# Attention output bias moved from the row loads of the FFN phase to an accumulating DMA into the stored residual rows

A Trainium2 kernel in raw Bass, reviewed for correctness before it was run.

## The reference

~~~python
import numpy as np
import jax
import jax.numpy as jnp
def _softmax(x, axis=-1):
    return jax.nn.softmax(x, axis=axis)
def _gelu(x):
    return jax.nn.gelu(x, approximate=True)
def _silu(x):
    return jax.nn.silu(x)
def _sigmoid(x):
    return jax.nn.sigmoid(x)
def _layernorm(x, axis=-1, eps=1e-05):
    m = jnp.mean(x, axis=axis, keepdims=True)
    v = jnp.var(x, axis=axis, keepdims=True)
    return (x - m) / jnp.sqrt(v + eps)
def _scatter_add(tgt, idx, src, axis=0):
    return tgt.at[idx].add(src)
def _segment_sum(src, seg, n):
    return jax.ops.segment_sum(src, seg, n)
kernel_name = 'mk_xattn_ffn_d1_seqx_r2_a729a8'
def setup_inputs(seed: int=0):
    np.random.seed(seed)
    _w = jnp.asarray
    def _rec_inputs():
        import jax
        import jax.numpy as jnp
        _rk = jax.random.key(seed)
        x = 7.22e-05 + 1 * jax.random.normal(jax.random.fold_in(_rk, 1), (8, 1024, 512), jnp.float32)
        _lenS = 1024 - jax.random.randint(jax.random.fold_in(_rk, 7), (8,), 0, max(1, 1024 // 4) + 1, jnp.int32)
        _lenS2 = 64 - jax.random.randint(jax.random.fold_in(_rk, 8), (8,), 0, max(1, 64 // 4) + 1, jnp.int32)
        _ctx_768P = jax.random.normal(jax.random.fold_in(_rk, 11), (8, 16, 384), jnp.float32)
        _ctx_768c = jax.random.dirichlet(jax.random.fold_in(_rk, 511), 0.3 * jnp.ones((16,), jnp.float32), (8, 64))
        _ctx_768t = jnp.einsum('bsk,bkd->bsd', _ctx_768c, _ctx_768P)
        _ctx_768t = _ctx_768t * jax.lax.rsqrt(jnp.mean(jnp.square(_ctx_768t)) + 1e-12) * 0.953939
        ctx_768 = -0.000191848 + 0.999787 * (_ctx_768t + 0.3 * jax.random.normal(jax.random.fold_in(_rk, 611), (8, 64, 384), jnp.float32))
        return (x, ctx_768)
    x, ctx_768 = _rec_inputs()
    def _L0_xattn_setup():
        import jax, jax.numpy as jnp
        import numpy as np
        NUM_HEADS = 16
        CLAMP = 10000.0
        key = jax.random.key(seed)
        ks = jax.random.split(key, 8)
        B, Nq, Nkv, Cq, Ckv = (4, 1024, 1024, 512, 384)
        s_q = 1.0 / np.sqrt(Cq)
        s_kv = 1.0 / np.sqrt(Ckv)
        return {'query': jax.random.normal(ks[0], (B, Nq, Cq), jnp.float32), 'key_value': jax.random.normal(ks[1], (B, Nkv, Ckv), jnp.float32), 'Wq': jax.random.normal(ks[2], (Cq, Cq), jnp.float32) * s_q, 'bq': jnp.zeros((Cq,), jnp.float32), 'Wk': jax.random.normal(ks[3], (Ckv, Cq), jnp.float32) * s_kv, 'bk': jnp.zeros((Cq,), jnp.float32), 'Wv': jax.random.normal(ks[4], (Ckv, Cq), jnp.float32) * s_kv, 'bv': jnp.zeros((Cq,), jnp.float32), 'Wo': jax.random.normal(ks[5], (Cq, Cq), jnp.float32) * s_q, 'bo': jnp.zeros((Cq,), jnp.float32)}
    _L0_xattn_all = _L0_xattn_setup()
    _L0_xattn_in = {k: v for k, v in _L0_xattn_all.items() if k in ('Wq', 'bq', 'Wk', 'bk', 'Wv', 'bv', 'Wo', 'bo')}
    del _L0_xattn_all
    def _L0_ffn_setup():
        import jax, jax.numpy as jnp
        import numpy as np
        B, S, D_MODEL, D_FF = (4, 1024, 512, 2048)
        def _quantum_transform(hidden, theta, w_real, w_imag):
            imag = w_imag * jnp.sin(theta + hidden * 0.1)
            quantum_phase = jnp.cos(theta) * w_real + jnp.sin(theta) * w_imag
            return hidden + quantum_phase * imag * 0.1
        key = jax.random.key(seed)
        ks = jax.random.split(key, 8)
        return {'x': jax.random.normal(ks[0], (B, S, D_MODEL), dtype=jnp.float32), 'W1': jax.random.normal(ks[1], (D_MODEL, D_FF), dtype=jnp.float32) * (1.0 / np.sqrt(D_MODEL)), 'b1': jnp.zeros((D_FF,), dtype=jnp.float32), 'quantum_phases': jax.random.normal(ks[2], (D_FF,), dtype=jnp.float32) * (2.0 * np.pi), 'quantum_weights_real': jax.random.normal(ks[3], (D_FF,), dtype=jnp.float32) * 0.1, 'quantum_weights_imag': jax.random.normal(ks[4], (D_FF,), dtype=jnp.float32) * 0.1, 'W2': jax.random.normal(ks[5], (D_FF, D_MODEL), dtype=jnp.float32) * (1.0 / np.sqrt(D_FF)), 'b2': jnp.zeros((D_MODEL,), dtype=jnp.float32)}
    _L0_ffn_all = _L0_ffn_setup()
    _L0_ffn_in = {k: v for k, v in _L0_ffn_all.items() if k in ('W1', 'b1', 'quantum_phases', 'quantum_weights_real', 'quantum_weights_imag', 'W2', 'b2')}
    del _L0_ffn_all
    return {'x': x, 'ctx_768': ctx_768, 'L0_xattn_Wq': _L0_xattn_in['Wq'], 'L0_xattn_bq': _L0_xattn_in['bq'], 'L0_xattn_Wk': _L0_xattn_in['Wk'], 'L0_xattn_bk': _L0_xattn_in['bk'], 'L0_xattn_Wv': _L0_xattn_in['Wv'], 'L0_xattn_bv': _L0_xattn_in['bv'], 'L0_xattn_Wo': _L0_xattn_in['Wo'], 'L0_xattn_bo': _L0_xattn_in['bo'], 'L0_ffn_W1': _L0_ffn_in['W1'], 'L0_ffn_b1': _L0_ffn_in['b1'], 'L0_ffn_quantum_phases': _L0_ffn_in['quantum_phases'], 'L0_ffn_quantum_weights_real': _L0_ffn_in['quantum_weights_real'], 'L0_ffn_quantum_weights_imag': _L0_ffn_in['quantum_weights_imag'], 'L0_ffn_W2': _L0_ffn_in['W2'], 'L0_ffn_b2': _L0_ffn_in['b2']}
def reference(x, ctx_768, L0_xattn_Wq, L0_xattn_bq, L0_xattn_Wk, L0_xattn_bk, L0_xattn_Wv, L0_xattn_bv, L0_xattn_Wo, L0_xattn_bo, L0_ffn_W1, L0_ffn_b1, L0_ffn_quantum_phases, L0_ffn_quantum_weights_real, L0_ffn_quantum_weights_imag, L0_ffn_W2, L0_ffn_b2):
    import jax
    import jax.numpy as jnp
    def _L0_xattn_ref(query, key_value, Wq, bq, Wk, bk, Wv, bv, Wo, bo):
        import jax, jax.numpy as jnp
        import numpy as np
        NUM_HEADS = 16
        CLAMP = 10000.0
        B, Nq, Cq = query.shape
        Nkv = key_value.shape[1]
        H = NUM_HEADS
        D = Cq // H
        scale = D ** (-0.5)
        q = (query @ Wq + bq).reshape(B, Nq, H, D).transpose(0, 2, 1, 3)
        k = (key_value @ Wk + bk).reshape(B, Nkv, H, D).transpose(0, 2, 1, 3)
        v = (key_value @ Wv + bv).reshape(B, Nkv, H, D).transpose(0, 2, 1, 3)
        attn = jnp.einsum('bhqd,bhkd->bhqk', q, k) * scale
        attn = jnp.clip(attn, -CLAMP, CLAMP)
        attn = jax.nn.softmax(attn, axis=-1)
        attn = jnp.where(jnp.any(jnp.isnan(attn)), jnp.asarray(1.0 / Nkv, attn.dtype), attn)
        x = jnp.einsum('bhqk,bhkd->bqhd', attn, v).reshape(B, Nq, Cq)
        return x @ Wo + bo
    def _L0_ffn_ref(x, W1, b1, quantum_phases, quantum_weights_real, quantum_weights_imag, W2, b2):
        import jax, jax.numpy as jnp
        import numpy as np
        B, S, D_MODEL, D_FF = (4, 1024, 512, 2048)
        def _quantum_transform(hidden, theta, w_real, w_imag):
            imag = w_imag * jnp.sin(theta + hidden * 0.1)
            quantum_phase = jnp.cos(theta) * w_real + jnp.sin(theta) * w_imag
            return hidden + quantum_phase * imag * 0.1
        hidden = jnp.einsum('bsd,df->bsf', x, W1) + b1
        q = _quantum_transform(hidden, quantum_phases, quantum_weights_real, quantum_weights_imag)
        act = jax.nn.relu(q)
        return jnp.einsum('bsf,fd->bsd', act, W2) + b2
    x = x + _L0_xattn_ref(_layernorm(x, axis=-1), ctx_768, L0_xattn_Wq, L0_xattn_bq, L0_xattn_Wk, L0_xattn_bk, L0_xattn_Wv, L0_xattn_bv, L0_xattn_Wo, L0_xattn_bo)
    x = x + _L0_ffn_ref(_layernorm(x, axis=-1), L0_ffn_W1, L0_ffn_b1, L0_ffn_quantum_phases, L0_ffn_quantum_weights_real, L0_ffn_quantum_weights_imag, L0_ffn_W2, L0_ffn_b2)
    return x
_drawn_inputs = setup_inputs
def setup_inputs(seed=0):
    import zlib
    import numpy as np
    out = dict(_drawn_inputs(seed))
    spreads = {'L0_xattn_bq': (0.0, 0.385),
     'L0_xattn_bk': (0.0, 2.0),
     'L0_xattn_bv': (0.0, 0.1),
     'L0_xattn_bo': (0.0, 0.1),
     'L0_ffn_b1': (0.0, 0.1),
     'L0_ffn_b2': (0.0, 0.1)}
    factors = {'L0_ffn_quantum_phases': 8.0,
     'L0_ffn_quantum_weights_real': 42.361,
     'L0_ffn_quantum_weights_imag': 8.0}
    for name, (base, spread) in spreads.items():
        noise = np.random.default_rng([zlib.crc32(name.encode()), seed]).standard_normal(out[name].shape)
        drawn = base * np.exp(spread * noise) if base else spread * noise
        out[name] = jnp.asarray(drawn.astype(out[name].dtype))
    for name, factor in factors.items():
        out[name] = (out[name] * factor).astype(out[name].dtype)
    return out
~~~

## The kernel before

This version passed the check below.

Parts that the change does not touch are left out, as marked.

~~~python
from contextlib import ExitStack
import math
import numpy as np
import concourse.bass as bass
from concourse import mybir
F32 = mybir.dt.float32
F32R = mybir.dt.float32r
I32 = mybir.dt.int32
ALU = mybir.AluOpType
ACT = mybir.ActivationFunctionType
AX_X = mybir.AxisListType.X
P = 128
BANKS, BANK = 8, 512
B, N, C = 8, 1024, 512
HEADS, KEYS, CK = 16, 64, 384
FF = 2048
D = C // HEADS
SCALE = float(D) ** -0.5
CLAMP = 10000.0
EPS = 1e-5
TOK = 512
TILES = B * N // TOK
TPB = N // TOK
NB = TOK // P
KC = C // P
KK = CK // P
HG = P // D
GROUPS = TILES * KC
GB = TPB * KC
SG = HG * KEYS
PAIRS = HG // 2
FC = FF // P
HALF1 = FC // 2
FP = FC // 2
FFN_PAIRS = TILES // 2
PLAIN = 2
STEPS_F = (FFN_PAIRS - 1) * FP
PRODUCTS = ("P1", "P6", "P4", "P2", "P5", "P7", "P3")
NP = len(PRODUCTS)
OPERANDS = ("B11", "B21", "T1", "T2", "T4", "T3", "B22")
MOVING = {"P1": "B11", "P2": "B21", "P3": "B22", "P4": "T4", "P5": "T1", "P6": "T2", "P7": "T3"}
BANK_OF = {"P1": 0, "P2": 0, "P6": 1, "P7": 1, "P5": 2, "P3": 2, "P4": 3}
OPENS = ("P1", "P6", "P5", "P4")
OPERAND_SUMS = ("T1", "T2", "T4", "T3")
# ... lines 45 to 47 left out
ROUND = 1.5 * 2.0 ** 23
TWO_PI = 2.0 * math.pi
SIN_SCALE = 6.283185
PI_DOWN = 3.1415925
PI_A = 6.28125
PI_B = float(np.float32(np.round((TWO_PI - PI_A) * 2.0 ** 20) / 2.0 ** 20))
PI_C = TWO_PI - PI_A - PI_B
LAG_A = 2
LAG_B = 3
SCORE_BUFS = 3
STAGE = 2
LATE_STAGE = STAGE + NB
ACTS = LAG_B + 1
XBUFS = 2
O_BUFS = 7
STEPS_A = GROUPS + LAG_A + NB
SWEPT = FC - 2
XT_AT = (1, 2, 6, 8, 9, 10, 11)
FIRST_XT_AT = (24, 25, 29, 30, 31)
FIRST_SUMS_AT = (28, 29, 30, 31)
T_SUMS_AT = (4, 5, 7, 8)
SUMS_AT, SUMS_EACH = 2, 3
GUARDED = TILES - 2
CONSTS = 5
WARM = 30, 2
PAR_REDUCED = 19
S_BANKS = NB * SG // BANK
TURNED = 2
# ... lines 76 to 89 left out
LAST_Y_BANKS = (5, 4, 7, 6, 5, 4)
XT0_BANKS = (3, 4, 6, 7)
K_BANKS, K_STEPS = (2, 3, 7, 5), (None, None, None, 1)
V_BANKS, V_STEPS = (2, 6, 2, 6), (0, 0, 1, 3)
K_SPLIT_STEPS = (None, None, 0, 1)
V_SPLIT_STEPS, V_LO_STEPS = (0, 1, 2, 5), (1, 2, 4, 6)
WO_STEPS = (3, 4, 5, 5)
WO_BY_POOL = (1, 3)
WARM_BANK = 1
# ... lines 99 to 107 left out
def xattn_ffn(nc, x, ctxt, wq, bq, wk, bk, wv, bv, wo, bo, w1, b1, phases, w_real, w_imag,
# ... lines 109 to 113 left out
    with stack:
        def sem(name):
            return stack.enter_context(nc.semaphore(name))
        def sems(name, n):
            return [sem(f"{name}{i}") for i in range(n)]
        def sbuf(where, name, shape, dt=F32):
            return where.enter_context(nc.sbuf_tensor(name, shape, dt))
# ... lines 121 to 213 left out
        psum = stack.enter_context(nc.psum_tensor("psum", [P, BANKS, BANK], F32))
# ... lines 215 to 232 left out
        par_step = sem("par_step")
        x_in = sems("x_in", XBUFS)
        first_in = sems("first_in", NB)
        res_in, x1_stored = sems("res_in", NB), sems("x1_stored", NB)
        out_stored, last_stored = sems("out_stored", XBUFS), sem("last_stored")
        weights_in = sems("weights_in", W1_SLOTS)
        wq_in, wo_in, w1_in = weights_in[:KC], weights_in[KC:], weights_in
        stage_in = sems("stage_in", STAGE) + kt_stored
        w_hi_done, w_lo_done = sem("w_hi_done"), sem("w_lo_done")
        stats_done, eps_done, rstd_done, xn_done = (sem(n) for n in ("stats_done", "eps_done", "rstd_done", "xn_done"))
        stats_raw, shift_rows_done = sem("stats_raw"), sem("shift_rows_done")
        q_full_done, halves_done = sem("q_full_done"), sem("halves_done")
        x1_whole = sem("x1_whole")
        xt_psum, xt_hi_done, xt_lo_done = sem("xt_psum"), sem("xt_hi_done"), sem("xt_lo_done")
        q_psum, q_hi_done, q_lo_done = sem("q_psum"), sem("q_hi_done"), sem("q_lo_done")
        s_psum, clip_done, square_done = sem("s_psum"), sem("clip_done"), sem("square_done")
        top_done, shift_done, exp_done = sem("top_done"), sem("shift_done"), sem("exp_done")
        total_done, inv_done, prob_done = sem("total_done"), sem("inv_done"), sem("prob_done")
        pt_psum, pt_hi_done, pt_lo_done = sem("pt_psum"), sem("pt_hi_done"), sem("pt_lo_done")
# ... lines 252 to 261 left out
        sin_done, wave_done = sem("sin_done"), sem("wave_done")
        act_hi_done, act_lo_done = sem("act_hi_done"), sem("act_lo_done")
        f_psum, rows_psum, y2_done = sem("f_psum"), sem("rows_psum"), sem("y2_done")
        w2_stored, parts_stored, sums_stored = sems("w2_stored", W2_SLOTS), sems("parts_stored", 2), sems("sums_stored", 2)
        sum_raw_in, sums_done, sum_hi_done, sum_lo_done = sems("sum_raw_in", 2), sem("sums_done"), sem("sum_hi_done"), sem("sum_lo_done")
        t_done, xo_hi_done, xo_lo_done = sem("t_done"), sem("xo_hi_done"), sem("xo_lo_done")
        acc_in, acc_biased, b2_biased = sems("acc_in", 2), sem("acc_biased"), sem("b2_biased")
        rows_added, out_added = sems("rows_added", 2), sems("out_added", 2)
        SPLIT0 = 2 * KC
        ffn_chunks = [("w1", f) for f in range(HALF1)]
        for f in range(FC):
            ffn_chunks += [("w2", f)] + [("w1", HALF1 + f)] * (f < FC - HALF1)
        FFN_CHUNKS = len(ffn_chunks)
        w1_split = {f: SPLIT0 + n + 1 for n, (kind, f) in enumerate(ffn_chunks) if kind == "w1"}
# ... lines 276 to 301 left out
        def pair_summed(j):
            p, rest = divmod(j - SUMS_AT, SUMS_EACH)
            return p if 0 <= p < FP and not rest else None
        def x_loads(T):
            return 16 * ((T + 1) // XBUFS - (T >= TILES and T % XBUFS == 0))
        def stats_blocks(i):
            if i < 2:
                return i + 1, range(NB)
            t, n = divmod(i, KC)
            return t + 2, half_blocks(n) if t and n < 2 and t + 2 < TILES else range(0)
        def scaled_tile(i):
            T = i // KC + 2
            return 1 if i == 1 else T if i % KC == KC - 1 and T < TILES else None
        def half_rows(part):
            return slice(part * NB // 2, (part + 1) * NB // 2)
        def by_pair(row):
            return row.rearrange("p (g c) -> p g c", g=2)
        def half_blocks(part):
            return range(part * NB // 2, (part + 1) * NB // 2)
        SQ = 32
        moved_out = turn_dram.rearrange("h b j a y -> h a j b y")
        moved_in = turn_dram.rearrange("h b j a y -> h (b j) (a y)").rearrange("h p (q x) -> h p q x", q=KC * NB)
        kt_squares = kt[:].bitcast(F32).rearrange("p g s c -> p (g s c)")
        def rows_to_turn(T, half):
            return x_sb[T % XBUFS][:, 2 * half:2 * half + 2, :].rearrange("p n (k b j) -> p k b n j", k=KC, b=NB)
        def kt_turned(half):
            return kt_squares[:, half * 2 * C:(half + 1) * 2 * C].rearrange("p (b k n j) -> p k b n j", b=NB, k=KC, n=2)
# ... lines 329 to 338 left out
        TURNED_TILES = TILES - TURNED
# ... lines 340 to 346 left out
        PLACE = {"B11": raw_operand("B11"), "B21": raw_operand("B21"), "B12": raw_operand("B12"),
# ... lines 348 to 358 left out
        def chain_at(i, kind):
            return PLAIN * FC + 4 * i + kind
        def first_half(T, c):
            return 2 * FC * T + c
        def second_half(T, c):
            return 2 * FC * T + FC + c
        def plain_hid(j):
            return p1_sb[:] if j % 3 == 2 else hid[:, j % 3, :]
        def turned_at(T):
            return TURNED_TILES + T - 1
        def whole_rows(T, half):
            return NB + 2 * (T - 1) + half + 1
        def plain_events():
            order = []
            for j in range(PLAIN * FC):
                t, f = divmod(j, FC)
                order.append(("chunk", j))
                if f >= LAG_B:
# ... lines 377 to 407 left out
        def _(sp):
# ... lines 409 to 414 left out
            def load_x(t):
                if t >= XBUFS:
                    sp.wait_ge(xt_lo_done, KC * (t - XBUFS + 1))
                sp.dma_start(x_sb[t % XBUFS][:], x_rows[t]).then_inc(x_in[t % XBUFS], 16)
            def carry_out(T, half):
                sp.wait_ge(a_turned, 2 * (T - TURNED) + half + 1)
# ... lines 421 to 473 left out
            for blk in range(NB):
                sp.dma_start(x_sb[0][:, blk, :], x_rows[0][:, blk, :]).then_inc(first_in[blk], 16)
            sp.dma_start(ctxt_sb[:], ctxt.rearrange("(k p) n -> p k n", p=P)).then_inc(ctx_in, 16)
            sp.dma_start(wk_sb[:], wk.rearrange("(k p) c -> p k c", p=P)).then_inc(kw_in, 16)
# ... lines 478 to 497 left out
            for n in range(STAGE):
                load_chunk(n)
            sp.dma_start(bo_row[:], bo.partition_broadcast(P)).then_inc(bo_in, 16)
            load_x(3)
            store_values(2)
# ... lines 503 to 509 left out
            for n in range(TILES * NB):
# ... lines 511 to 529 left out
                sp.wait_ge(y_done, n + 1)
                sp.dma_start(x1_rows[t][:, blk, :], res[:, blk, :]).then_inc(x1_stored[blk], 16)
                if 0 < n < TILES * NB - NB + 1:
                    t1, blk1 = divmod(n + NB - 1, NB)
                    sp.wait_ge(x1_stored[blk1], 16 * t1)
                    sp.dma_start(res[:, blk1, :], x_rows[t1][:, blk1, :]).then_inc(res_in[blk1], 16)
                if blk == NB - 1 and t < HALF1:
                    load_chunk(STAGE + t)
                if blk == NB - 1 and HALF1 <= t < HALF1 + 2 * len(W1_PARTS):
                    store_part(0, t - HALF1)
                if n == NB * GUARDED + 1:
                    sp.wait_ge(guard_done, 1)
                    sp.wait_ge(xt_lo_done, KC * TILES)
                    for blk1 in range(NB):
                        sp.dma_start(x_sb[0][:, blk1, :], x1_rows[0][:, blk1, :]).then_inc(first_in[blk1], 16)
                    sp.dma_start(x_sb[1][:], x1_rows[1]).then_inc(x_in[1], 16)
            def rows_out(T, half):
                w = turned_at(T)
                sp.wait_ge(a_turned, 2 * w + half + 1)
# ... lines 549 to 590 left out
            def load_rows(T):
                if T == PLAIN:
                    sp.wait_ge(xt_psum, KC * (TURNED + 1))
                elif T == PLAIN + 1:
                    sp.wait_ge(xt_lo_done, KC * (TILES + 2))
                else:
                    sp.wait_ge(xo_lo_done, NP * (T // 2 - 2) + (NP if T % 2 else OPERANDS.index("T4") + 1))
                if T >= GUARDED:
                    sp.wait_ge(last_done, 2)
                    for blk in range(NB):
                        sp.wait_ge(x1_stored[blk], 16 * TILES)
                sp.dma_start(x_sb[T % 2][:], x1_rows[T]).then_inc(x_in[T % 2], 16)
            def load_acc(T):
                if T >= 2:
                    sp.wait_ge(out_stored[T % 2], 16 * (T // 2))
                elif T == 1:
                    sp.wait_ge(w_lo_done, SPLIT0 + FFN_CHUNKS)
                sp.dma_start(acc[:, T % 2], x1_rows[T]).then_inc(acc_in[T % 2], 16)
            def store_acc(T):
                sp.wait_ge(y2_done, NB * (T + 1))
                sp.dma_start(out_rows[T], acc[:, T % 2]).then_inc(out_stored[T % 2], 16)
            load_rows(2)
            sp.wait_ge(last_done, 2)
            for blk in range(NB):
                sp.wait_ge(x1_stored[blk], 16 * TILES)
            for n in later_chunks(1):
                load_chunk(n)
            for j in range(PLAIN * FC):
                for n in later_chunks(j + 2):
                    load_chunk(n)
                if j >= FC:
                    load_w2(j)
                if j == 2:
                    sp.dma_start(b2_row[:], b2.partition_broadcast(P)).then_inc(b2_in, 16)
                    load_acc(0)
                if 1 <= j <= FC:
# ... lines 627 to 698 left out
        def _(pool):
# ... lines 700 to 719 left out
                pool.tensor_tensor(v_parts[:, :, 1, :], by_pair(v_sb[:, n, :]), v_parts[:, :, 0, :].bitcast(F32), ALU.subtract)\
                    .then_inc(vn_lo_done, 1)
            def q_to_lo(i):
                pool.wait_ge(q_hi_done, i + 1)
                pool.tensor_tensor(q_lo[:, i % 2, :], q_full[:], q_hi[:, i % 2, :].bitcast(F32), ALU.subtract)\
                    .then_inc(q_lo_done, 1)
            def add_first_bias(n):
                pool.wait_ge(first_in[n], 32)
                if n == 0:
                    pool.wait_ge(bo_in, 16)
                pool.tensor_tensor(x_sb[0][:, n, :], x_sb[0][:, n, :], bo_row[:], ALU.add).then_inc(x1_whole, 1)
            def add_row_bias(T, half):
                blocks = slice(half * NB // 2, (half + 1) * NB // 2)
                pool.wait_ge(x_in[T % 2], x_loads(TILES + T))
                rows = x_sb[T % 2][:, blocks, :]
                pool.tensor_tensor(rows, rows, bo_row[:].unsqueeze(1).to_broadcast([P, NB // 2, C]), ALU.add)\
                    .then_inc(x1_whole, 1)
            rsqrt(0)
            def reduce_phase(dst, src, tmp, part, done):
                pool.tensor_scalar(tmp, src, 1.0 / TWO_PI, ROUND, ALU.mult, ALU.add).then_inc(par_step, 1)
                pool.wait_ge(par_step, done + 1)
                pool.tensor_scalar(tmp, tmp, ROUND, None, ALU.subtract).then_inc(par_step, 1)
                pool.wait_ge(par_step, done + 2)
                for n, two_pi_part in enumerate((PI_A, PI_B, PI_C)):
                    pool.tensor_scalar(part, tmp, -two_pi_part, None, ALU.mult).then_inc(par_step, 1)
                    pool.wait_ge(par_step, done + 3 + 2 * n)
                    pool.tensor_tensor(dst, dst if n else src, part, ALU.add).then_inc(par_step, 1)
                    pool.wait_ge(par_step, done + 4 + 2 * n)
            pool.wait_ge(par_in, 64)
            reduce_phase(red[:, 1, :], par[:, 0, :], red[:, 0, :], red[:, 5, :], 0)
            pool.tensor_scalar(red[:, 2, :], red[:, 1, :], math.pi / 2, None, ALU.add).then_inc(par_step, 1)
            pool.wait_ge(par_step, 9)
            reduce_phase(red[:, 7, :], red[:, 2, :], red[:, 0, :], red[:, 5, :], 9)
            pool.tensor_scalar(red[:, 3, :], red[:, 1, :], PI_DOWN, -PI_DOWN, ALU.min, ALU.max).then_inc(par_step, 1)
            pool.tensor_scalar(red[:, 4, :], red[:, 7, :], PI_DOWN, -PI_DOWN, ALU.min, ALU.max).then_inc(par_step, 1)
            pool.wait_ge(par_step, PAR_REDUCED)
            pool.tensor_scalar(red[:, 6, :], par[:, 3, :], 0.1, None, ALU.mult).then_inc(par_step, 1)
            pool.wait_ge(par_step, PAR_REDUCED + 1)
            pool.tensor_tensor(red[:, 2, :], red[:, 6, :], red[:, 1, :], ALU.add).then_inc(par_step, 1)
            pool.wait_ge(par_step, PAR_REDUCED + 2)
            pool.tensor_scalar(u_shift[:], red[:, 2, :], 1.0 / TWO_PI, None, ALU.mult).then_inc(par_step, 1)
            pool.tensor_scalar(p_shift[:], red[:, 1, :], 1.0 / TWO_PI, None, ALU.mult).then_inc(par_step, 1)
            def scale_rows(i):
                if i:
                    pool.wait_ge(inv_done, i)
                    rows = prob[:, (i - 1) % SCORE_BUFS]
                    pool.tensor_tensor(rows, rows, inv[:, (i - 1) % 2, :].unsqueeze(2)
                                       .to_broadcast([P, NB * HG, KEYS]), ALU.mult).then_inc(prob_done, 1)
            for i in range(GROUPS + 1):
                if i:
# ... lines 770 to 781 left out
                if i < GROUPS:
                    pool.wait_ge(top_done, i + 1)
                    rows = prob[:, i % SCORE_BUFS]
                    pool.tensor_tensor(rows, rows, top[:, i % 2, :].unsqueeze(2).to_broadcast([P, NB * HG, KEYS]),
                                       ALU.subtract).then_inc(shift_done, 1)
                if i + 1 < GROUPS and i not in (KC, KC + 1):
                    q_to_lo(i + 1)
                if scales_last(i):
                    scale_rows(i)
                if has_burst(i):
                    rsqrt(scaled_tile(i + 1))
                for k in WO_BY_POOL:
                    if WO_STEPS[k] == i:
                        pool.wait_ge(w_hi_done, KC + k + 1)
                        pool.tensor_tensor(wo_lo[:, k, :], res[:, k, :], wo_hi[:, k, :].bitcast(F32), ALU.subtract)\
                            .then_inc(w_lo_done, 1)
            pool.wait_ge(nan_count, 4)
            count = pool.alloc_register("rows_without_nan")
            pool.reg_load(count, ok_count[0:1, 0:1])
            fixed = [0, 0, 0]
            def loaded(tile, rows):
                pool.dma_start(tile, rows).then_inc(fix_in, 16)
                fixed[0] += 1
                pool.wait_ge(fix_in, 16 * fixed[0])
            def added(instruction):
                instruction.then_inc(fix_add, 1)
                fixed[1] += 1
                pool.wait_ge(fix_add, fixed[1])
            def stored(rows, tile):
                pool.dma_start(rows, tile).then_inc(fix_out, 16)
                fixed[2] += 1
                pool.wait_ge(fix_out, 16 * fixed[2])
            def uniform(n, rows, tile, u_row, room, b):
                loaded(tile, rows(x_rows))
                loaded(u_row, u_dram[b].partition_broadcast(P))
                added(pool.tensor_tensor(tile, tile, u_row.unsqueeze(1).to_broadcast([P, tile.shape[1], C]), ALU.add))
                for blk in range(tile.shape[1]):
                    row = tile[:, blk, :]
                    added(pool.tensor_scalar(room, row, 0.0, None, ALU.mult))
                    added(pool.tensor_scalar(room.bitcast(I32), room, 0.0, None, ALU.is_equal))
                    added(pool.tensor_tensor(row.bitcast(I32), row.bitcast(I32), room.bitcast(I32), ALU.mult))
                stored(rows(x1_rows), tile)
            def spoil(t):
                rows, outs, u_row = x_sb[0][:], x_sb[1][:], temps[:, 0, 0:C]
                loaded(rows, x_rows[t])
                loaded(u_row, u_dram[t // TPB].partition_broadcast(P))
                loaded(outs, out_rows[t])
                added(pool.tensor_tensor(rows, rows, u_row.unsqueeze(1).to_broadcast([P, NB, C]), ALU.add))
                added(pool.tensor_scalar(rows, rows, 0.0, None, ALU.mult))
                width = C
# ... lines 832 to 835 left out
                stored(out_rows[t], outs)
            def fold(tile, room, width, adds, moves):
                while width > 1:
                    width //= 2
                    pool.dma_start(room[0:width], tile[width:2 * width]).then_inc(mean_moved, 16)
                    moves += 1
                    pool.wait_ge(mean_moved, 16 * moves)
                    pool.tensor_tensor(tile[0:width], tile[0:width], room[0:width], ALU.add).then_inc(mean_step, 1)
                    adds += 1
                    pool.wait_ge(mean_step, adds)
                return adds, moves
            def mean_outputs():
# ... lines 848 to 850 left out
                for quad in range(B // NB):
                    for b in range(NB):
                        for s, to in enumerate((tile, room)):
# ... lines 854 to 856 left out
                            pool.wait_ge(mean_moved, 16 * moves)
                    pool.tensor_tensor(tile[0:KEYS], tile[0:KEYS], room[0:KEYS], ALU.add).then_inc(mean_step, 1)
                    adds += 1
                    pool.wait_ge(mean_step, adds)
                    adds, moves = fold(tile, room, KEYS, adds, moves)
                    pool.dma_start(u_quads[quad:quad + 1], tile[0:1]).then_inc(mean_moved, 16)
                    moves += 1
                    pool.wait_ge(mean_moved, 16 * moves)
                means = halves[:].rearrange("p h k -> p (h k)")[:, 0:KC * B].rearrange("p (k b) -> p k b", b=B)
                for k in range(KC):
# ... lines 867 to 869 left out
                    pool.wait_ge(mean_moved, 16 * moves)
                pool.tensor_scalar(means, means, 1.0 / KEYS, None, ALU.mult).then_inc(mean_step, 1)
                adds += 1
                pool.wait_ge(mean_step, adds)
# ... lines 874 to 877 left out
                for quad in range(B // NB):
                    for b in range(NB):
                        pool.tensor_tensor(tile[:], weights, means[:, :, NB * quad + b].unsqueeze(2).to_broadcast([P, KC, C]),
                                           ALU.mult).then_inc(mean_step, 1)
                        pool.wait_ge(mean_step, adds + 1)
                        pool.tensor_tensor(tile[:, 0:2, :], tile[:, 0:2, :], tile[:, 2:4, :], ALU.add).then_inc(mean_step, 1)
                        pool.wait_ge(mean_step, adds + 2)
                        pool.tensor_tensor(room[:, b, :], tile[:, 0, :], tile[:, 1, :], ALU.add).then_inc(mean_step, 1)
                        adds += 3
                        pool.wait_ge(mean_step, adds)
                    adds, moves = fold(room, tile, P, adds, moves)
                    pool.dma_start(u_quads[quad:quad + 1], room[0:1]).then_inc(mean_moved, 16)
                    moves += 1
                    pool.wait_ge(mean_moved, 16 * moves)
            with pool.If_ne(count, P):
                pool.wait_ge(xt_lo_done, KC * TILES)
                mean_outputs()
                for blk in range(NB):
                    pool.wait_ge(x1_stored[blk], 16 * GUARDED)
                for t in range(GUARDED):
                    uniform(t, lambda x: x[t], x_sb[0][:], x_sb[1][:, 0, :], x_sb[1][:, 1, :], t // TPB)
            pool.memset(ones[:], 1.0).then_inc(guard_done, 1)
            for n in range(NB):
                add_first_bias(n)
            rsqrt(TILES)
            pool.wait_ge(shift_rows_done, TILES + 1)
            for half in range(2):
                add_row_bias(1, half)
            spare = kt[:].bitcast(F32).rearrange("p g s c -> p (g s) c")
            with pool.If_ne(count, P):
                for blk in range(NB):
                    pool.wait_ge(x1_stored[blk], 16 * TILES)
                for m in range((TILES - GUARDED) * NB):
                    t, blk = GUARDED + m // NB, m % NB
                    uniform(GUARDED + m, lambda x: x[t][:, blk:blk + 1, :], spare[:, 0:1, :], spare[:, 1, :], spare[:, 2, :],
                            t // TPB)
            pool.memset(ones[:], 1.0).then_inc(last_done, 1)
            for j in range(FC + HALF1):
                pool.wait_ge(turns_done, j + 1)
                if j == 3:
                    rsqrt(TILES + 1)
                if j == 4:
                    pool.wait_ge(b2_in, 16)
                    pool.tensor_tensor(b2_row[:], b2_row[:], bo_row[:], ALU.add).then_inc(b2_biased, 1)
                    pool.wait_ge(b2_biased, 1)
                if pair_summed(j) is not None:
                    add_parts(pool, pair_summed(j))
                if j == 9:
                    rsqrt(TILES + 2)
                if j == 20:
                    rsqrt(TILES + 3)
            def add_row_bias_by_dma(T):
                pool.wait_ge(x_in[T % 2], x_loads(TILES + T))
                pool.dma_start(x_sb[T % 2][:], bo_row[:].unsqueeze(1).to_broadcast([P, NB, C]), accum_op=ALU.add)\
                    .then_inc(rows_added[T % 2], 16)
            def add_last_bias_by_dma(T):
                pool.wait_ge(acc_in[T % 2], 16 * (T // 2 + 1))
                pool.dma_start(acc[:, T % 2], b2_row[:].unsqueeze(1).to_broadcast([P, NB, C]), accum_op=ALU.add)\
                    .then_inc(out_added[T % 2], 16)
            for T in range(1, FFN_PAIRS):
                more = T + 1 < FFN_PAIRS
                if more:
                    add_row_bias_by_dma(2 * T + 2)
                add_last_bias_by_dma(2 * T)
                if more:
                    add_row_bias_by_dma(2 * T + 3)
                    rsqrt(TILES + 2 * T + 2)
                    rsqrt(TILES + 2 * T + 3)
                add_last_bias_by_dma(2 * T + 1)
            with pool.If_ne(count, P):
                for s in range(2):
                    pool.wait_ge(out_stored[s], 16 * (FFN_PAIRS - s))
# ... lines 950 to 953 left out
        def _(act):
# ... lines 955 to 965 left out
            def xt_to_hi(T, k, bank):
                act.wait_ge(xt_psum, min(T, TURNED) * KC + k + 1)
                act.activation(xt_hi[:, k, :], psum[:, bank, :], ACT.Copy).then_inc(xt_hi_done, 1)
            def layer_rows(T, blocks, half_done=None):
                if 0 < T < TILES:
                    act.wait_ge(x_in[T % XBUFS], x_loads(T))
                act.wait_ge(shift_rows_done, T + 1)
                for n in blocks:
                    rows = x_sb[T % XBUFS][:, n, :]
                    last = act.activation(rows, rows, ACT.Identity, bias=shift_rows[:, T % 2, n:n + 1],
                                          scale=rstd[:, T % 2, n:n + 1])
                last.then_inc(xn_done if NB - 1 in blocks or T == 0 else half_done, 1)
            def ffn_rows(T, half):
                layer_rows(TILES + T, half_blocks(half), rows_half)
# ... lines 980 to 997 left out
            act.activation(bq_sb[:], bq_sb[:], ACT.Copy, scale=SCALE).then_inc(bq_scaled, 1)
            act.wait_ge(first_in[0], 16)
            layer_rows(0, range(1))
            act.wait_ge(ctx_in, 16)
# ... lines 1002 to 1093 left out
            def operand_hi(T, j):
# ... lines 1095 to 1105 left out
                elif slot_of(j) < 2:
                    act.wait_ge(h_psum, PLAIN * FC)
                else:
                    act.wait_ge(h_psum, FC + HALF1)
# ... lines 1110 to 1136 left out
            def keep_p1(i):
                act.wait_ge(prod, at_prod(i, "P1"))
                if i == 0:
                    act.wait_ge(act_lo_done, PLAIN * FC - 2)
                act.wait_ge(v_done, i)
                act.activation(p1_sb[:], psum[:, BANK_OF["P1"], :], ACT.Copy).then_inc(p1_done, 1)
# ... lines 1143 to 1183 left out
            for j in range(PLAIN * FC):
# ... lines 1185 to 1200 left out
                if j == 0:
                    for blk in range(NB):
                        act.wait_ge(x1_stored[blk], 16 * TILES)
                    act.wait_ge(last_done, 2)
                for n in later_chunks(j):
# ... lines 1206 to 1249 left out
        def _(dve):
            def layer_stats(T, blocks):
                if T and T < TILES:
                    dve.wait_ge(x_in[T % XBUFS], x_loads(T))
                if T >= 2:
                    dve.wait_ge(shift_rows_done, T - 1)
                for n in blocks:
                    if T == TILES:
                        dve.wait_ge(x1_whole, n + 1)
                    elif T > TILES + PLAIN + 1:
                        dve.wait_ge(rows_added[T % 2], 16 * ((T - TILES) // 2 - 1))
                    elif T > TILES:
                        dve.wait_ge(x1_whole, whole_rows(T - TILES, n // 2))
                    if T == 0:
                        dve.wait_ge(first_in[n], 16)
                    dve.bn_stats(stats[:, T % 2, n, :], x_sb[T % XBUFS][:, n, :]).then_inc(stats_raw, 1)
                if NB - 1 in blocks:
                    dve.wait_ge(stats_raw, NB * (T + 1))
                    for n in range(NB):
                        last = dve.bn_aggr(mv[:, T % 2, n, :], stats[:, T % 2, n, :])
                    last.then_inc(stats_done, 1)
                    dve.wait_ge(stats_done, T + 1)
                    dve.tensor_scalar(var_eps[:, T % 2, :], mv[:, T % 2, :, 1], EPS, None, ALU.add)\
                        .then_inc(eps_done, 1)
            def layer_shift(T):
                dve.wait_ge(rstd_done, T + 1)
                dve.scalar_tensor_tensor(out=shift_rows[:, T % 2, :], in0=mv[:, T % 2, :, 0], scalar=-1.0,
                                         in1=rstd[:, T % 2, :], op0=ALU.mult, op1=ALU.mult)\
                    .then_inc(shift_rows_done, 1)
            def xt_to_lo(T, k, bank):
                dve.wait_ge(xt_hi_done, T * KC + k + 1)
# ... lines 1281 to 1312 left out
            layer_shift(0)
            dve.wait_ge(shift_rows_done, 1)
            for n in range(1, NB):
                last = dve.tensor_scalar(x_sb[0][:, n, :], x_sb[0][:, n, :], rstd[:, 0, n:n + 1],
# ... lines 1317 to 1552 left out
            def wave(q):
# ... lines 1554 to 1556 left out
                else:
                    i, kind = divmod(q - PLAIN * FC, 4)
                    f = 2 * (i % FP) + (kind in (1, 2))
                    if kind == 0:
                        dve.wait_ge(hid_done, PLAIN * FC + i + 1)
                    rows = hid[:, kind, :] if kind < 2 else late_hid[:, f, :]
                dve.wait_ge(sin_done, q + 1)
# ... lines 1564 to 1572 left out
            def add_outputs(T):
                for n in range(NB):
                    if T >= PLAIN:
                        dve.wait_ge(out_added[T % 2], 16 * (T // 2))
                    else:
                        dve.wait_ge(acc_biased, 2 * T + n // 2 + 1)
                    if n < NB - 1:
                        dve.wait_ge(rows_psum, (NB - 1) * T + n + 1)
                    else:
                        dve.wait_ge(f_psum, FC * (T + 1))
                    rows = acc[:, T % 2, n, :]
                    dve.tensor_tensor(rows, psum[:, Y2_BANK + n, :], rows, ALU.add).then_inc(y2_done, 1)
            def add_row_bias(T, half):
                dve.wait_ge(x_in[T % 2], x_loads(TILES + T))
                rows = x_sb[T % 2][:, half_rows(half), :]
                dve.tensor_tensor(rows, rows, bo_row[:].unsqueeze(1).to_broadcast([P, NB // 2, C]), ALU.add)\
                    .then_inc(x1_whole, 1)
            def add_last_bias(T, half):
                dve.wait_ge(acc_in[T % 2], 16 * (T // 2 + 1))
                if T == 0:
                    dve.wait_ge(b2_biased, 1)
                rows = acc[:, T % 2, half_rows(half), :]
                dve.tensor_tensor(rows, rows, b2_row[:].unsqueeze(1).to_broadcast([P, NB // 2, C]), ALU.add)\
                    .then_inc(acc_biased, 1)
            def operand_sum(T, name):
                j = OPERAND_SUMS.index(name)
                if name == "T1":
# ... lines 1600 to 1620 left out
            for j in range(PLAIN * FC):
# ... lines 1622 to 1631 left out
                if j in (1, 2):
                    layer_stats(TILES + 1, half_blocks(j - 1))
                if j == 3:
                    layer_shift(TILES + 1)
                if j in (5, 6):
                    turn_late_rows(1, j - 5)
                if j in (6, 7):
                    add_row_bias(2, j - 6)
                if j in (7, 8):
                    layer_stats(TILES + 2, half_blocks(j - 7))
                if j == 9:
                    layer_shift(TILES + 2)
                if j in (11, 12):
                    turn_late_rows(2, j - 11)
                if j in (13, 14):
                    add_last_bias(0, j - 13)
                if j in (18, 19):
                    add_row_bias(3, j - 18)
                    layer_stats(TILES + 3, half_blocks(j - 18))
                if j == 20:
                    layer_shift(TILES + 3)
                if j in (22, 23):
                    turn_late_rows(3, j - 22)
                if j:
                    positive_lo(j - 1)
                if j == 0:
                    for blk in range(NB):
                        dve.wait_ge(x1_stored[blk], 16 * TILES)
                    dve.wait_ge(last_done, 2)
                for n in later_chunks(j):
# ... lines 1662 to 1728 left out
        def _(pe):
# ... lines 1730 to 1782 left out
            for i in range(STEPS_A):
# ... lines 1784 to 1868 left out
                if 0 <= late < GROUPS:
# ... lines 1870 to 1876 left out
                    elif i > LAG_A + KC:
                        pe.wait_ge(y_done, i - LAG_A - KC)
                    for j in range(PAIRS):
                        pe.wait_ge(pt_lo_done, PAIRS * late + j + 1)
# ... lines 1881 to 1899 left out
            def strassen(i, name):
# ... lines 1901 to 1904 left out
                if name == "P1":
                    pe.wait_ge(hid_done, PLAIN * FC + i)
                elif name == "P6" and i:
                    pe.wait_ge(v_done, i)
# ... lines 1909 to 1958 left out
def kernel(x, ctx_768, L0_xattn_Wq, L0_xattn_bq, L0_xattn_Wk, L0_xattn_bk, L0_xattn_Wv, L0_xattn_bv, L0_xattn_Wo,
# ... lines 1960 to 1975 left out
    for name, a in laid_out.items():
        a = np.ascontiguousarray(a)
        arrays[f"in_{name}"] = a
        args.append(nc.dram_tensor(f"in_{name}", a.shape, mybir.dt.from_np(a.dtype), kind="ExternalInput").ap())
    out = nc.dram_tensor("out", (B, N, C), F32, kind="ExternalOutput").ap()
    x1_dram = nc.dram_tensor("x1_dram", (B * N, C), F32, kind="Internal").ap()
    v_dram = nc.dram_tensor("v_dram", (B, KEYS, 2, 2, 2 * P), F32, kind="Internal").ap()
    k_dram = nc.dram_tensor("k_dram", (P, KC, 2, B * KEYS), F32, kind="Internal").ap()
    u_dram = nc.dram_tensor("u_dram", (B, C), F32, kind="Internal").ap()
    turn_dram = nc.dram_tensor("turn_dram", (2, NB, P // NB, NB, 2 * C // NB), F32, kind="Internal").ap()
    w1s = nc.dram_tensor("w1s", (FP, NP, P, 4 * P), F32, kind="Internal").ap()
    w2s = nc.dram_tensor("w2s", (FC, P, 2 * C), F32, kind="Internal").ap()
# ... lines 1988 to 1991 left out
~~~

## The change

The attention output bias `bo` is now added once per 512-token tile, in DRAM, by an accumulating DMA from the Pool queue into `x1_rows[t]` as soon as that tile's four blocks are stored. The FFN phase then loads rows that already hold the full residual. The separate bias adds on Pool, on DVE and by DMA after each load disappear, and `b2_row` no longer has to absorb `bo`. One semaphore, `x1_biased`, replaces `x1_whole`, `rows_added` and `b2_biased`.

~~~diff
--- before.py
+++ after.py
@@ -241,9 +241,8 @@
         w_hi_done, w_lo_done = sem("w_hi_done"), sem("w_lo_done")
         stats_done, eps_done, rstd_done, xn_done = (sem(n) for n in ("stats_done", "eps_done", "rstd_done", "xn_done"))
         stats_raw, shift_rows_done = sem("stats_raw"), sem("shift_rows_done")
         q_full_done, halves_done = sem("q_full_done"), sem("halves_done")
-        x1_whole = sem("x1_whole")
         xt_psum, xt_hi_done, xt_lo_done = sem("xt_psum"), sem("xt_hi_done"), sem("xt_lo_done")
         q_psum, q_hi_done, q_lo_done = sem("q_psum"), sem("q_hi_done"), sem("q_lo_done")
         s_psum, clip_done, square_done = sem("s_psum"), sem("clip_done"), sem("square_done")
         top_done, shift_done, exp_done = sem("top_done"), sem("shift_done"), sem("exp_done")
@@ -264,10 +263,10 @@
         f_psum, rows_psum, y2_done = sem("f_psum"), sem("rows_psum"), sem("y2_done")
         w2_stored, parts_stored, sums_stored = sems("w2_stored", W2_SLOTS), sems("parts_stored", 2), sems("sums_stored", 2)
         sum_raw_in, sums_done, sum_hi_done, sum_lo_done = sems("sum_raw_in", 2), sem("sums_done"), sem("sum_hi_done"), sem("sum_lo_done")
         t_done, xo_hi_done, xo_lo_done = sem("t_done"), sem("xo_hi_done"), sem("xo_lo_done")
-        acc_in, acc_biased, b2_biased = sems("acc_in", 2), sem("acc_biased"), sem("b2_biased")
-        rows_added, out_added = sems("rows_added", 2), sems("out_added", 2)
+        acc_in, acc_biased = sems("acc_in", 2), sem("acc_biased")
+        x1_biased, out_added = sem("x1_biased"), sems("out_added", 2)
         SPLIT0 = 2 * KC
         ffn_chunks = [("w1", f) for f in range(HALF1)]
         for f in range(FC):
             ffn_chunks += [("w2", f)] + [("w1", HALF1 + f)] * (f < FC - HALF1)
@@ -313,8 +312,11 @@
             T = i // KC + 2
             return 1 if i == 1 else T if i % KC == KC - 1 and T < TILES else None
         def half_rows(part):
             return slice(part * NB // 2, (part + 1) * NB // 2)
+        def biased_tile(i):
+            t, late = divmod(i - LAG_A - 2 * KC - 1, KC)
+            return t if t >= 0 and not late else None
         def by_pair(row):
             return row.rearrange("p (g c) -> p g c", g=2)
         def half_blocks(part):
             return range(part * NB // 2, (part + 1) * NB // 2)
@@ -365,10 +367,8 @@
         def plain_hid(j):
             return p1_sb[:] if j % 3 == 2 else hid[:, j % 3, :]
         def turned_at(T):
             return TURNED_TILES + T - 1
-        def whole_rows(T, half):
-            return NB + 2 * (T - 1) + half + 1
         def plain_events():
             order = []
             for j in range(PLAIN * FC):
                 t, f = divmod(j, FC)
@@ -538,8 +538,9 @@
                 if blk == NB - 1 and HALF1 <= t < HALF1 + 2 * len(W1_PARTS):
                     store_part(0, t - HALF1)
                 if n == NB * GUARDED + 1:
                     sp.wait_ge(guard_done, 1)
+                    sp.wait_ge(x1_biased, 16 * 2)
                     sp.wait_ge(xt_lo_done, KC * TILES)
                     for blk1 in range(NB):
                         sp.dma_start(x_sb[0][:, blk1, :], x1_rows[0][:, blk1, :]).then_inc(first_in[blk1], 16)
                     sp.dma_start(x_sb[1][:], x1_rows[1]).then_inc(x_in[1], 16)
@@ -596,16 +597,16 @@
                 else:
                     sp.wait_ge(xo_lo_done, NP * (T // 2 - 2) + (NP if T % 2 else OPERANDS.index("T4") + 1))
                 if T >= GUARDED:
                     sp.wait_ge(last_done, 2)
-                    for blk in range(NB):
-                        sp.wait_ge(x1_stored[blk], 16 * TILES)
+                sp.wait_ge(x1_biased, 16 * (T + 1))
                 sp.dma_start(x_sb[T % 2][:], x1_rows[T]).then_inc(x_in[T % 2], 16)
             def load_acc(T):
                 if T >= 2:
                     sp.wait_ge(out_stored[T % 2], 16 * (T // 2))
                 elif T == 1:
                     sp.wait_ge(w_lo_done, SPLIT0 + FFN_CHUNKS)
+                sp.wait_ge(x1_biased, 16 * (T + 1))
                 sp.dma_start(acc[:, T % 2], x1_rows[T]).then_inc(acc_in[T % 2], 16)
             def store_acc(T):
                 sp.wait_ge(y2_done, NB * (T + 1))
                 sp.dma_start(out_rows[T], acc[:, T % 2]).then_inc(out_stored[T % 2], 16)
@@ -722,19 +723,15 @@
             def q_to_lo(i):
                 pool.wait_ge(q_hi_done, i + 1)
                 pool.tensor_tensor(q_lo[:, i % 2, :], q_full[:], q_hi[:, i % 2, :].bitcast(F32), ALU.subtract)\
                     .then_inc(q_lo_done, 1)
-            def add_first_bias(n):
-                pool.wait_ge(first_in[n], 32)
-                if n == 0:
-                    pool.wait_ge(bo_in, 16)
-                pool.tensor_tensor(x_sb[0][:, n, :], x_sb[0][:, n, :], bo_row[:], ALU.add).then_inc(x1_whole, 1)
-            def add_row_bias(T, half):
-                blocks = slice(half * NB // 2, (half + 1) * NB // 2)
-                pool.wait_ge(x_in[T % 2], x_loads(TILES + T))
-                rows = x_sb[T % 2][:, blocks, :]
-                pool.tensor_tensor(rows, rows, bo_row[:].unsqueeze(1).to_broadcast([P, NB // 2, C]), ALU.add)\
-                    .then_inc(x1_whole, 1)
+            def add_bias_rows(t):
+                for blk in range(NB):
+                    pool.wait_ge(x1_stored[blk], 16 * (t + 1))
+                if t:
+                    pool.wait_ge(x1_biased, 16 * t)
+                pool.dma_start(x1_rows[t], bo_row[:].unsqueeze(1).to_broadcast([P, NB, C]), accum_op=ALU.add)\
+                    .then_inc(x1_biased, 16)
             rsqrt(0)
             def reduce_phase(dst, src, tmp, part, done):
                 pool.tensor_scalar(tmp, src, 1.0 / TWO_PI, ROUND, ALU.mult, ALU.add).then_inc(par_step, 1)
                 pool.wait_ge(par_step, done + 1)
@@ -789,8 +786,12 @@
                 if scales_last(i):
                     scale_rows(i)
                 if has_burst(i):
                     rsqrt(scaled_tile(i + 1))
+                if biased_tile(i) == 0:
+                    pool.wait_ge(bo_in, 16)
+                if biased_tile(i) is not None:
+                    add_bias_rows(biased_tile(i))
                 for k in WO_BY_POOL:
                     if WO_STEPS[k] == i:
                         pool.wait_ge(w_hi_done, KC + k + 1)
                         pool.tensor_tensor(wo_lo[:, k, :], res[:, k, :], wo_hi[:, k, :].bitcast(F32), ALU.subtract)\
@@ -814,8 +815,9 @@
             def uniform(n, rows, tile, u_row, room, b):
                 loaded(tile, rows(x_rows))
                 loaded(u_row, u_dram[b].partition_broadcast(P))
                 added(pool.tensor_tensor(tile, tile, u_row.unsqueeze(1).to_broadcast([P, tile.shape[1], C]), ALU.add))
+                added(pool.tensor_tensor(tile, tile, bo_row[:].unsqueeze(1).to_broadcast([P, tile.shape[1], C]), ALU.add))
                 for blk in range(tile.shape[1]):
                     row = tile[:, blk, :]
                     added(pool.tensor_scalar(room, row, 0.0, None, ALU.mult))
                     added(pool.tensor_scalar(room.bitcast(I32), room, 0.0, None, ALU.is_equal))
@@ -891,23 +893,18 @@
                     pool.wait_ge(mean_moved, 16 * moves)
             with pool.If_ne(count, P):
                 pool.wait_ge(xt_lo_done, KC * TILES)
                 mean_outputs()
-                for blk in range(NB):
-                    pool.wait_ge(x1_stored[blk], 16 * GUARDED)
+                pool.wait_ge(x1_biased, 16 * GUARDED)
                 for t in range(GUARDED):
                     uniform(t, lambda x: x[t], x_sb[0][:], x_sb[1][:, 0, :], x_sb[1][:, 1, :], t // TPB)
             pool.memset(ones[:], 1.0).then_inc(guard_done, 1)
-            for n in range(NB):
-                add_first_bias(n)
             rsqrt(TILES)
-            pool.wait_ge(shift_rows_done, TILES + 1)
-            for half in range(2):
-                add_row_bias(1, half)
+            for t in range(GUARDED, TILES):
+                add_bias_rows(t)
             spare = kt[:].bitcast(F32).rearrange("p g s c -> p (g s) c")
             with pool.If_ne(count, P):
-                for blk in range(NB):
-                    pool.wait_ge(x1_stored[blk], 16 * TILES)
+                pool.wait_ge(x1_biased, 16 * TILES)
                 for m in range((TILES - GUARDED) * NB):
                     t, blk = GUARDED + m // NB, m % NB
                     uniform(GUARDED + m, lambda x: x[t][:, blk:blk + 1, :], spare[:, 0:1, :], spare[:, 1, :], spare[:, 2, :],
                             t // TPB)
@@ -917,31 +914,22 @@
                 if j == 3:
                     rsqrt(TILES + 1)
                 if j == 4:
                     pool.wait_ge(b2_in, 16)
-                    pool.tensor_tensor(b2_row[:], b2_row[:], bo_row[:], ALU.add).then_inc(b2_biased, 1)
-                    pool.wait_ge(b2_biased, 1)
                 if pair_summed(j) is not None:
                     add_parts(pool, pair_summed(j))
                 if j == 9:
                     rsqrt(TILES + 2)
                 if j == 20:
                     rsqrt(TILES + 3)
-            def add_row_bias_by_dma(T):
-                pool.wait_ge(x_in[T % 2], x_loads(TILES + T))
-                pool.dma_start(x_sb[T % 2][:], bo_row[:].unsqueeze(1).to_broadcast([P, NB, C]), accum_op=ALU.add)\
-                    .then_inc(rows_added[T % 2], 16)
             def add_last_bias_by_dma(T):
                 pool.wait_ge(acc_in[T % 2], 16 * (T // 2 + 1))
                 pool.dma_start(acc[:, T % 2], b2_row[:].unsqueeze(1).to_broadcast([P, NB, C]), accum_op=ALU.add)\
                     .then_inc(out_added[T % 2], 16)
             for T in range(1, FFN_PAIRS):
                 more = T + 1 < FFN_PAIRS
-                if more:
-                    add_row_bias_by_dma(2 * T + 2)
                 add_last_bias_by_dma(2 * T)
                 if more:
-                    add_row_bias_by_dma(2 * T + 3)
                     rsqrt(TILES + 2 * T + 2)
                     rsqrt(TILES + 2 * T + 3)
                 add_last_bias_by_dma(2 * T + 1)
             with pool.If_ne(count, P):
@@ -1254,13 +1242,11 @@
                 if T >= 2:
                     dve.wait_ge(shift_rows_done, T - 1)
                 for n in blocks:
                     if T == TILES:
-                        dve.wait_ge(x1_whole, n + 1)
-                    elif T > TILES + PLAIN + 1:
-                        dve.wait_ge(rows_added[T % 2], 16 * ((T - TILES) // 2 - 1))
+                        dve.wait_ge(first_in[n], 32)
                     elif T > TILES:
-                        dve.wait_ge(x1_whole, whole_rows(T - TILES, n // 2))
+                        dve.wait_ge(x_in[T % 2], x_loads(T))
                     if T == 0:
                         dve.wait_ge(first_in[n], 16)
                     dve.bn_stats(stats[:, T % 2, n, :], x_sb[T % XBUFS][:, n, :]).then_inc(stats_raw, 1)
                 if NB - 1 in blocks:
@@ -1581,17 +1567,12 @@
                     else:
                         dve.wait_ge(f_psum, FC * (T + 1))
                     rows = acc[:, T % 2, n, :]
                     dve.tensor_tensor(rows, psum[:, Y2_BANK + n, :], rows, ALU.add).then_inc(y2_done, 1)
-            def add_row_bias(T, half):
-                dve.wait_ge(x_in[T % 2], x_loads(TILES + T))
-                rows = x_sb[T % 2][:, half_rows(half), :]
-                dve.tensor_tensor(rows, rows, bo_row[:].unsqueeze(1).to_broadcast([P, NB // 2, C]), ALU.add)\
-                    .then_inc(x1_whole, 1)
             def add_last_bias(T, half):
                 dve.wait_ge(acc_in[T % 2], 16 * (T // 2 + 1))
                 if T == 0:
-                    dve.wait_ge(b2_biased, 1)
+                    dve.wait_ge(b2_in, 16)
                 rows = acc[:, T % 2, half_rows(half), :]
                 dve.tensor_tensor(rows, rows, b2_row[:].unsqueeze(1).to_broadcast([P, NB // 2, C]), ALU.add)\
                     .then_inc(acc_biased, 1)
             def operand_sum(T, name):
@@ -1634,10 +1615,8 @@
                 if j == 3:
                     layer_shift(TILES + 1)
                 if j in (5, 6):
                     turn_late_rows(1, j - 5)
-                if j in (6, 7):
-                    add_row_bias(2, j - 6)
                 if j in (7, 8):
                     layer_stats(TILES + 2, half_blocks(j - 7))
                 if j == 9:
                     layer_shift(TILES + 2)
@@ -1645,9 +1624,8 @@
                     turn_late_rows(2, j - 11)
                 if j in (13, 14):
                     add_last_bias(0, j - 13)
                 if j in (18, 19):
-                    add_row_bias(3, j - 18)
                     layer_stats(TILES + 3, half_blocks(j - 18))
                 if j == 20:
                     layer_shift(TILES + 3)
                 if j in (22, 23):
~~~

## The check

The check is the build for the chip, then a run in the instruction-level simulator with its race detector on. The run must end, and the outputs must be finite and agree with the reference within bounds. The ways it can end:

A. it passes
B. a data race: two accesses to the same memory (SBUF, PSUM or DRAM) that nothing orders, a PSUM bank conflict among them
C. a semaphore race: a wait that different increments can meet, or an increment or clear that is not ordered with a wait and can change what the wait sees
D. deadlock or hang: instructions wait on each other for ever, whether the build finds the cycle, the simulator stops, or the run times out
E. NaN or inf turns up in an output or on the way
F. wrong values: finite, but they differ from the reference by more than the check allows
G. a read of memory that was never written or still holds another tile's data, or an access out of bounds
H. the build refuses the kernel: no space, an operand or instruction that the hardware rules do not allow, or a check of the builder such as low-precision accumulation
I. the chip stops the program with an error

## The review, before the run

The riskiest parts are the new wait inside Pool's attention loop and the ordering on `x1_dram`.

**Coverage of tiles.** `biased_tile(i)` computes `divmod(i - 11, 4)`, so tile t is taken at i = 11 + 4t. Pool's loop runs i = 0..64, which gives t = 0..13. That is exactly `GUARDED` = 14 tiles. `for t in range(GUARDED, TILES)` adds 14 and 15, so every tile gets the bias once.

**Deadlock in the loop.** At i = 4t+11 Pool waits for `x1_stored[blk] >= 16*(t+1)`, that is, for the store of block 4t+3.
- PE's guard `pe.wait_ge(y_done, i - LAG_A - KC)` and `STEPS_A` = 70 place block n at step n+6, so block 4t+3 falls at step 4t+9.
- By this point Pool has issued the shift of group 4t+11, the scaling of group 4t+10 and, where the loop still has them, `q_to_lo(4t+12)` and `rsqrt(t+4)`. Nothing at step 4t+9 needs a later Pool instruction.
- SP must reach that store too. Its trip 4t+3 should depend only on work near step 4t+9, such as turned rows whose `rsqrt` Pool finished earlier. Some of SP's trip is not shown, so this place deserves the least trust; the slack is about two steps.

**Deadlock at the tail.** SP at n = 57 waits for `guard_done`. Pool reaches it after tile 13's bias, which needs stores only up to n = 55. `rsqrt(TILES)` precedes the waits for tiles 14 and 15, so DVE's `layer_shift(TILES)` is not held behind them. The last stores need nothing further from Pool.

**DRAM order on `x1_rows[t]`.**
- Store before accumulate: Pool waits for all four `x1_stored` values. Stores on one such semaphore are serialized by the `res` reload, which waits for `16 * t1`.
- Accumulate before load: the loads at n = 57 wait for 32, and `load_rows` and `load_acc` wait for `16 * (T + 1)`.
- Different tiles are disjoint, so tile t's accumulate may overlap tile t+1's stores.

**`x1_biased` counts.** Each DMA adds 16, and DMA t is issued only after `x1_biased >= 16 * t`. A partial increment from a later DMA therefore cannot satisfy an earlier wait. The final value is 256.

**DVE statistics.** For T = 16, `first_in[n] >= 32` is the x load plus the x1 load. For T = 17, `x_loads` is 16·9: eight odd x tiles and x1 row 1. For T = 18 it is 16·8: tiles 2..14 and row 2. These match the loads issued. ACT still follows through `shift_rows_done`.

**Orderings lost with the removed waits.**
- Pool's `first_in` wait and its `shift_rows_done` wait are gone. `rsqrt(TILES)` depends on the statistics of the reloaded tile, and that reload follows both `guard_done` and `xt_lo_done >= KC * TILES`. This orders reuse of both `rstd` slots.
- The two memsets of `ones` stay ordered through the same chain.
- In the FFN loop `x_sb` loses a writer; DVE waits for `x_in` directly.

**Bias arithmetic.** Rows and `acc` both come from x1 + `bo`, and `acc` then gains only `b2`. DVE waits for `b2_in` before its first use and Pool waits for it at j == 4. `uniform` now adds `bo_row` itself, because it overwrites biased rows; its counters in `fixed` follow. Only the rounding order changes.

**DMA legality.** The accumulate is issued from Pool; the Trainium skill's page "DMA: Bandwidth & Descriptors" ties accumulation to that queue and describes it for HBM destinations as well as SBUF. Source and destination are fp32, and the broadcast source shape `[P, NB, C]` was already used with `accum_op`. `bo_row` is guarded by `bo_in` and nothing shown rewrites it. The destination bytes are written before they are read.

**Names.** In the code shown, no use of `x1_whole`, `whole_rows`, `rows_added` or `b2_biased` remains.

Chances: A 0.82, B 0.05, C 0.02, D 0.05, E 0.005, F 0.02, G 0.01, H 0.02, I 0.005.

Forecast: A.

## The result

The version passed the check.

## An earlier try

An earlier version of this change failed with a semaphore race:

~~~text
SemaphoreRace: SP (I-765) waits for semaphore $250 x1_biased >= 32, which can be met by Pool (I-2976) (incremented it to 16), Pool (I-3020) (incremented it to 32) and also by Pool (I-3501) (incremented it to 208), Pool (I-3540) (incremented it to 224): on hardware the wait may pass after either.
~~~

From that version to this one:

~~~diff
--- before.py
+++ after.py
@@ -721,18 +721,20 @@
                 pool.tensor_tensor(v_parts[:, :, 1, :], by_pair(v_sb[:, n, :]), v_parts[:, :, 0, :].bitcast(F32), ALU.subtract)\
                     .then_inc(vn_lo_done, 1)
             def q_to_lo(i):
                 pool.wait_ge(q_hi_done, i + 1)
                 pool.tensor_tensor(q_lo[:, i % 2, :], q_full[:], q_hi[:, i % 2, :].bitcast(F32), ALU.subtract)\
                     .then_inc(q_lo_done, 1)
             def add_bias_rows(t):
                 for blk in range(NB):
                     pool.wait_ge(x1_stored[blk], 16 * (t + 1))
+                if t:
+                    pool.wait_ge(x1_biased, 16 * t)
                 pool.dma_start(x1_rows[t], bo_row[:].unsqueeze(1).to_broadcast([P, NB, C]), accum_op=ALU.add)\
                     .then_inc(x1_biased, 16)
             rsqrt(0)
             def reduce_phase(dst, src, tmp, part, done):
                 pool.tensor_scalar(tmp, src, 1.0 / TWO_PI, ROUND, ALU.mult, ALU.add).then_inc(par_step, 1)
                 pool.wait_ge(par_step, done + 1)
                 pool.tensor_scalar(tmp, tmp, ROUND, None, ALU.subtract).then_inc(par_step, 1)
                 pool.wait_ge(par_step, done + 2)
                 for n, two_pi_part in enumerate((PI_A, PI_B, PI_C)):
~~~

## Why

The place that decides the outcome is the single semaphore `x1_biased`, shared by sixteen accumulating DMAs. Each adds 16, and consumers read the count as "tiles 0 to T are biased", for example `sp.wait_ge(x1_biased, 16 * (T + 1))`. That reading is only right if no increment of a later tile's DMA arrives before the DMAs of the earlier tiles have completed.

The order comes from two lines in `add_bias_rows`: `if t:` and `pool.wait_ge(x1_biased, 16 * t)`. Pool issues the DMA of tile t only after the DMAs of tiles 0 to t-1 have landed in full. At most one DMA on this semaphore is then in flight, so a count of 16·(T+1) can only mean tiles 0 to T.

The earlier try decides this. It differs from the passing version only by those two lines, and it failed: "SP (I-765) waits for semaphore $250 x1_biased >= 32". The detector named the increments to 16 and 32, and also those to 208 and 224. Pool issues the DMAs in tile order, so 208 = 16·13 is tile 12 and 224 = 16·14 is tile 13. The wait for 32 stands before the reload of tiles 0 and 1. Without the chain, Pool can reach `guard_done` with all fourteen guarded DMAs issued and none known to have landed. The count could then reach 32 from later tiles while rows 0 or 1 were still unbiased.

The Trainium skill, on the page "DMA: Bandwidth & Descriptors", gives the mechanism: a DMA's 16 increments arrive one engine at a time, so two DMAs in flight on one semaphore can fill each other's count.

With the chain, Pool has seen 208 before it issues tile 13's DMA, and so before it signals `guard_done`. SP's wait for 32 follows `sp.wait_ge(guard_done, 1)` and is already met there.

The other risky places:

- **Store before accumulate.** Pool waits for `pool.wait_ge(x1_stored[blk], 16 * (t + 1))` on all four blocks. Dropping it would let the accumulate meet the store on the same bytes (not run).
- **Accumulate before load.** `load_rows` and `load_acc` both wait for `x1_biased`. This also covers the removed waits on `x1_stored`, because the accumulate itself follows the stores.
- **Coverage.** `divmod(i - 11, 4)` over i = 0..64 gives tiles 0 to 13. The tail loop over `range(GUARDED, TILES)` gives 14 and 15. Each tile is biased once.
- **Bias counted once.** `acc` is now loaded from biased rows, so the add of `bo_row` into `b2_row` had to go. Keeping it would have added `bo` twice to the output (not run).
- **Progress.** The new self-wait concerns a DMA that Pool issued earlier, so it adds no cycle. The waits on `x1_stored` inside the attention loop leave about two steps by the review's count, and the passing run ended. An earlier step for `biased_tile` could have stalled Pool ahead of work those stores need (not run).

The evidence does not settle two points. Nothing printed shows that the run entered the `pool.If_ne(count, P)` branches, where `uniform` now adds `bo_row` itself. How far the slack in Pool's loop could shrink was not run.

## On a chip

The chain rests on the full count of a DMA meaning that its data has landed, which the Trainium skill's page "DMA: Bandwidth & Descriptors" supports for trn2, so the ordering should carry over. Whether the DMA's accumulate rounds on the chip as it does in the simulator, and what Pool's added waits cost in time, rests on nothing shown.

## The review in hindsight

The forecast was right, and the step that decided it is the one the earlier try confirms: "DMA t is issued only after `x1_biased >= 16 * t`. A partial increment from a later DMA therefore cannot satisfy an earlier wait." That names the exact line whose absence caused the semaphore race.

The review ranked this below the deadlock risk and named SP's trip, which Pool's wait in the attention loop depends on, as the place deserving the least trust. That was a fair choice, since part of that trip is left out and the run had to settle it. It gave C only 0.02, which fits a version in which the chain is already present.

It did not state that SP's wait for `16 * 2` is already met once `guard_done` has been seen. That does not affect the conclusion.

## What to carry to other kernels

When several DMAs share one semaphore and a waiter takes the count to mean that particular ones are done, check that every later DMA on it is issued only after the full count of those. Issuing them from one engine in order is not enough, because their increments can interleave. When an addition moves from the readers to the stored data, follow every reader and every path that rewrites that data, and check that the term is counted exactly once.
